# A change to a kernel

A Trainium2 kernel in raw Bass. Each change is traced through the code before it is run; then its result is given, and at the end why.

## The inputs

From the reference program:

~~~python
kernel_name = 'mk_gnn_resnorm_d2_gnn_r32_619fd0'
~~~

The reference program's inputs, by name, type and shape:

~~~text
x: float32 [3125, 128]
src: int32 [100000]
dst: int32 [100000]
edge_weight: float32 [100000]
L0_gnn_Wm: float32 [257, 128]
L0_gnn_bm: float32 [128]
L0_gnn_W1: float32 [256, 128]
L0_gnn_b1: float32 [128]
L0_gnn_W2: float32 [128, 128]
L0_gnn_b2: float32 [128]
L1_gnn_W1l: float32 [256, 128]
L1_gnn_b1l: float32 [256]
L1_gnn_W1r: float32 [256, 128]
L1_gnn_W2l: float32 [128, 256]
L1_gnn_b2l: float32 [128]
L1_gnn_W2r: float32 [128, 256]
~~~

## The kernel

This version passes the check below. Parts that the changes do not touch are left out, as marked.

~~~python
import concourse.bass as bass
from concourse import mybir
from contextlib import ExitStack
P = 128
N = 3125
F = 128
HID2 = 256
E = 100000
NT = -(-N // P)
LASTN = N - (NT - 1) * P
SB = 256
NS = -(-E // SB)
LASTE = E - (NS - 1) * SB
NG = -(-NS // 2)
BB = -(-NS // P)
BLAST = NS - (BB - 1) * P
EW = 2 * NG * SB
W = 13
COLS = NT * W
AW = N + W
AWORDS = NT * AW // 2
HR = 5
GR = 3
MR = 3
RC = 16
XG = 4
NX = -(-NT // XG)
NODST = 4095
BIG = 1.7e38
EPS = 1e-5
SLACK = 32
NBL = -(-N // 512)
STARTS = "a superbatch's first destination node, which is below N"
def size(t):
    return LASTN if t == NT - 1 else P
def last_group(t):
    return min(NG - 1, 8 * t + 9)
def turn(t):
    return NG + 2 if t == NT - 1 else last_group(t)
def supers(g):
    return range(2 * g, min(2 * g + 2, NS))
def edges(g):
    return len(supers(g)) * SB
def gnn_kernel(nc, x, src, dst, w, Wm, bm, W1, b1, W2, b2, W1lT, b1l, W1rT, W2lT, b2l, W2rT, out):
    f32, i32, bf16, f16 = mybir.dt.float32, mybir.dt.int32, mybir.dt.bfloat16, mybir.dt.float16
    ALU, ACT = mybir.AluOpType, mybir.ActivationFunctionType
    def dram(name, shape, dt=f32):
        return nc.dram_tensor(name, shape, dt, kind="Internal").ap()
# ... lines 49 to 60 left out
    with ctx:
        def sb(name, shape, dt=f32):
            return ctx.enter_context(nc.sbuf_tensor(name, shape, dt))
        def sem(name):
            return ctx.enter_context(nc.semaphore(name))
        def carve(base, *shapes):
            at, views = 0, []
            for dt, *dims in shapes:
                words = 1
                for d in dims:
                    words *= d
                words = -(-words // 2) if dt in (bf16, f16) else words
                v = base[:, at:at + words]
                v = v if dt == f32 else v.bitcast(dt)
                n = 1
                for d in dims:
                    n *= d
                v = v[:, 0:n]
                if len(dims) == 2:
                    v = v.rearrange("p (a b) -> p a b", b=dims[1])
                if len(dims) == 3:
                    v = v.rearrange("p (a b c) -> p a b c", b=dims[1], c=dims[2])
                if len(dims) == 4:
                    v = v.rearrange("p (a b c d) -> p a b c d", b=dims[1], c=dims[2], d=dims[3])
                at += words
                views.append(v)
            assert at <= base.shape[1], (at, base.shape)
            return views
        ident = sb("ident", [P, P])
        ones_b = sb("ones_b", [P, P], bf16)
        one_r = sb("one_r", [1, P])
        eps = sb("eps", [P, 1])
        scale_c = sb("scale_c", [P, NT])
        large = sb("large", [P, 1], i32)
        cols = sb("cols", [P, 5])
        b2_r = sb("b2_r", [1, F])
        ww9 = sb("ww9", [P, F], bf16)
        w1a, w1b, wc, w2 = (sb(n, [P, F]) for n in ("w1a", "w1b", "wc", "w2"))
        w1r = sb("w1r", [P, HID2])
        st = sb("st", [P, 2, 6])
        mv = sb("mv", [P, 2, 2])
        sd = sb("sd", [P, 2])
        rs = sb("rs", [P, 2])
        bm_c, b1_c, c0_c, b1l_c = cols[:, 0:1], cols[:, 1:2], cols[:, 2:3], cols[:, 3:5]
        adj_w = sb("adj_w", [P, AWORDS])
        adj = adj_w[:, :].bitcast(bf16).rearrange("p (h n) -> p h n", n=AW)
# ... lines 107 to 114 left out
            (f32, F), (f32, F), (bf16, 3, F), (bf16, 2))
        AREA = 14592
        area = sb("area", [P, AREA])
        (src_n, lo_n, key_n, key3_n, key2_n, gring, hot_l, hot_d, hot_x, S, Ub, mask, edge, sel, i_key, i_lo, i_hi, i_rel,
         aggU, xr, xTt, hasB, tmp, hT, pt, zr, scB) = carve(
            area,
            (i32, 2, NS), (f32, 2, NS), (f32, 2, NS), (bf16, 2, 2 * NG), (bf16, NS + 1),
            (f32, GR * 4, F),
# ... lines 123 to 127 left out
        x1t = hT
# ... lines 129 to 140 left out
            (i32, NT), (f32, F), (f32, F), (f32, P), (f32, F), (f32, P), (f32, 2, P), (f32, F), (f32, F), (f32, F),
            (f32, F), (f32, HID2), (f32, 2, F), (f32, 2, F), (f32, F), (f32, F))
        bank = [ctx.enter_context(nc.psum_tensor(f"bank{i}", [P, 512], f32)) for i in range(8)]
        T_BANK, U_BANK, A_BANK, M0, M1 = bank[0:2], bank[2:4], bank[4:6], bank[6], bank[7]
        clean, clean_p, consts, order = sem("clean"), sem("clean_p"), sem("consts"), sem("order")
        l_x = [sem(f"l_x{i}") for i in range(4)]
        l_src, l_dst, l_w, l_next, l_starts, l_ws, l_par, l_ww = (
# ... lines 148 to 157 left out
        landed = [sem(f"landed{i}") for i in range(GR)]
        l_mask = [sem(f"l_mask{i}") for i in range(MR)]
        l_wp = [sem(f"l_wp{i}") for i in range(MR)]
        t_ps, scanned, u_ps, ub_sb = sem("t_ps"), sem("scanned"), sem("u_ps"), sem("ub_sb")
        made, picked, ae_ps, ae_sb = sem("made"), sem("picked"), sem("ae_ps"), sem("ae_sb")
        l_xr, xr_T, xr_sb, deg_ps, scale_sb, scale_st = (
            sem(n) for n in ("l_xr", "xr_T", "xr_sb", "deg_ps", "scale_sb", "scale_st"))
        v_ps, hid_sb, o_ps, y_sb, var_sb, sd_sb = (sem(n) for n in ("v_ps", "hid_sb", "o_ps", "y_sb", "var_sb", "sd_sb"))
        x1_sb, x1_T, x1T_sb, zr_ps, zr_sb, parts_sb = (
            sem(n) for n in ("x1_sb", "x1_T", "x1T_sb", "zr_ps", "zr_sb", "parts_sb"))
# ... lines 168 to 182 left out
        IN, LANDED = 64, 32
        PE_RUN, ACT_RUN, DVE_RUN = 2 * NS, NS, 3 * NS + 1
        PE_TILE, ACT_TILE, DVE_TILE = (5, 3, 0), (4, 2, 1), (7, 2, 5)
        DVE_COUNT = 3 * NS + 5
# ... lines 187 to 199 left out
        def tiled(table, t, m):
            return table[t * P:(t + m) * P, :].rearrange("(t p) f -> p t f", p=P)
        def slots(k, off):
            return k - off if 0 <= k - off < NG else None
        def tiles(k, off):
            return [t for t in range(NT) if turn(t) + off == k]
        SLOTS = NG + 11
        PAIRS = [(t, min(2, NT - t)) for t in range(0, NT, 2)]
        def pairs_of(j):
            return [n for n, (t, m) in enumerate(PAIRS) if t // 4 == j]
        def width(j):
            return min(512, N - 512 * j)
        @block.sync
        def _(sp):
# ... lines 214 to 263 left out
            def usual():
# ... lines 265 to 270 left out
                def load_tile(t):
                    if t:
                        sp.wait_ge(y_sb, t)
                    sp.dma_start(xr[0:size(t), :], x[t * P:t * P + size(t), :]).then_inc(l_xr, 16)
                def store_scale(t):
                    k = size(t)
                    sp.wait_ge(scale_sb, t + 1)
                    sp.dma_start(scale_d[0:1, t * P:t * P + k], scB[0:1, 0:k]).then_inc(scale_st, 16)
                def store_x1(t):
                    k = size(t)
                    sp.wait_ge(x1_sb, t + 1)
                    sp.dma_start(x1_d[t * P:t * P + k, :], x1t[0:k, :]).then_inc(x1_st, 16)
                    if t < NT - 2:
                        sp.wait_ge(parts_sb, t + 1)
                        sp.dma_start(parts_d[t * P:t * P + k, :], pt[0:k, :, :].rearrange("p a f -> p (a f)")).then_inc(x1_st, 16)
                def store_zr(t):
                    k = size(t)
                    sp.wait_ge(zr_sb, t + 1)
                    sp.dma_start(zr_d.rearrange("(a p) n -> p a n", p=P)[:, :, t * P:t * P + k], zr[:, :, 0:k]).then_inc(zr_st, 16)
                for k in range(NG + 2):
                    if k < NG:
                        load_edges(k)
                    for t in tiles(k, 1):
                        load_tile(t)
                    for t in tiles(k, 8):
                        store_scale(t)
                    for t in tiles(k, 11):
                        store_x1(t)
                        store_zr(t)
                sp.wait_ge(made, NS)
                sp.wait_ge(picked, NG)
                sp.wait_ge(t_ps, NG)
                sp.wait_ge(ae_ps, NS)
                sp.wait_ge(ae_sb, NS)
                sp.wait_ge(x1_st, 32 * (NT - 2))
                for i, (a, b) in enumerate(((0, 8), (8, 16), (16, NT - 2))):
# ... lines 307 to 321 left out
                def load_zr(j):
                    if j:
                        sp.wait_ge(h1_pre, j)
                    if j == 5:
                        sp.wait_ge(zr_st, 16 * NT)
                    sp.dma_start(zrT[:, :, 0:width(j)],
                                 zr_d.rearrange("(a p) n -> p a n", p=P)[:, :, 512 * j:512 * j + width(j)]).then_inc(l_zr, 16)
# ... lines 329 to 331 left out
                def load_x1(n):
                    t, m = PAIRS[n]
                    if n >= 2:
                        sp.wait_ge(r_st, 16 * (n - 1))
                    sp.dma_start(x1g[0:size(t), n % 2, 0:m, :], rows_of(x1_d, n)).then_inc(l_x1[n % 2], 16)
                def store_r(n):
                    t, m = PAIRS[n]
                    sp.wait_ge(r_sb, n + 1)
                    sp.dma_start(rows_of(r_d, n), x1g[0:size(t), n % 2, 0:m, :]).then_inc(r_st, 16)
# ... lines 341 to 347 left out
                sp.wait_ge(zr_st, 16 * NT)
                load_x1(0)
                load_x1(1)
                for j in range(NBL + 2):
                    if j + 1 < NBL:
                        load_scale(j + 1)
                    if 0 < j < NBL:
                        load_zr(j)
                    for n in pairs_of(j - 2):
                        store_r(n)
                        if n + 2 < len(PAIRS):
                            load_x1(n + 2)
                sp.wait_ge(r_st, 16 * len(PAIRS))
                sp.wait_ge(l1_ps, NBL)
                def load_rx(t):
                    if t >= 3:
# ... lines 364 to 434 left out
        def _(act):
# ... lines 436 to 482 left out
            def usual():
                starts = []
                def adjacent(g):
                    for s in supers(g):
                        if s % RC == 0:
                            starts[:] = nc.values_load_multi_w_load_instructions(
                                d0_r[:, s:min(s + RC, NS)], engines=[mybir.EngineType.Activation], min_val=0, max_val=N - 1,
                                skip_runtime_bounds_check_because=STARTS)[1]
                        at = starts[s % RC]
                        act.wait_ge(ae_ps, s + 1)
                        if s:
                            act.wait_ge(ae_sb, s)
                        nc.scalar.copy(adj[:, :, bass.ds(at, W)], A_BANK[s % 2][:, 0:COLS].rearrange("p (h w) -> p h w", w=W))
                        nc.scalar.copy(aggU[:, bass.ds(at, W)], A_BANK[s % 2][:, 384:384 + W]).then_inc(ae_sb, 1)
                def messages(g):
                    n = edges(g)
                    act.wait_ge(u_ps, g + 1)
                    if g:
                        act.wait_ge(ae_ps, 2 * g)
                    nc.scalar.copy(Ub[:, 0:n], U_BANK[g % 2][:, 0:n]).then_inc(ub_sb, 1)
                def copy_xr(t):
                    act.wait_ge(xr_T, t + 1)
                    nc.scalar.copy(xTt[:, 0:size(t)], M0[:, 0:size(t)]).then_inc(xr_sb, 1)
                def root(t):
                    act.wait_ge(var_sb, t + 1)
                    nc.scalar.activation(sd[0:size(t), 0:1], mv[0:size(t), 0, 1:2], ACT.Sqrt, bias=eps[0:size(t), :]).then_inc(sd_sb, 1)
                def copy_x1T(t):
                    act.wait_ge(x1_T, t + 1)
                    nc.scalar.copy(xTt[:, 0:size(t)], M1[:, 256:256 + size(t)]).then_inc(x1T_sb, 1)
                def copy_zr(t):
                    act.wait_ge(zr_ps, t + 1)
                    if t:
                        act.wait_ge(zr_st, 16 * t)
                    for a in range(2):
                        last = nc.scalar.activation(zr[:, a, 0:size(t)], M1[:, a * P:a * P + size(t)], ACT.Identity, bias=b1l_c[:, a:a + 1])
                    last.then_inc(zr_sb, 1)
                for k in range(SLOTS):
                    if slots(k, 2) is not None:
                        adjacent(k - 2)
                    if slots(k, 1) is not None:
                        messages(k - 1)
                    for t in tiles(k, 3):
                        copy_xr(t)
                    for t in tiles(k, 5):
                        root(t)
                    for t in tiles(k, 6):
                        copy_x1T(t)
                    for t in tiles(k, 7):
                        copy_zr(t)
                def relu(j):
                    act.wait_ge(h1_pre, j + 1)
                    nc.scalar.activation(hB[:, :, 0:width(j)], hB[:, :, 0:width(j)], ACT.Relu).then_inc(h1_sb, 1)
                def of_pair(n, i):
                    t, m = PAIRS[n]
                    return gparts[0:size(t), t:t + m, i * F:(i + 1) * F]
                def split(n):
                    t, m = PAIRS[n]
                    k = size(t)
                    act.wait_ge(gr_ps, n + 1)
                    nc.scalar.copy(of_pair(n, 0), bank[5 + n % 3][0:k, 0:m * HID2].rearrange("p (t f) -> p t f", f=HID2)[:, :, 0:F]).then_inc(g_high, 1)
                    act.wait_ge(g_rest, n + 1)
                    nc.scalar.copy(of_pair(n, 1), gres[0:k, 0:m, :]).then_inc(g_mid, 1)
                for j in range(NBL + 2):
                    if 0 <= j - 1 < NBL:
                        relu(j - 1)
                    for n in pairs_of(j - 2):
                        split(n)
                for t in range(NT):
                    act.wait_ge(z_var, t + 1)
                    nc.scalar.activation(sd[0:size(t), t % 2:t % 2 + 1], mv[0:size(t), t % 2, 1:2], ACT.Sqrt,
                                         bias=eps[0:size(t), :]).then_inc(z_sd, 1)
            def general():
                def run(q, i):
# ... lines 556 to 644 left out
        def _(dve):
            linked = [0]
            def link(ins):
                linked[0] += 1
                ins.then_inc(order, 1)
                dve.wait_ge(order, linked[0])
# ... lines 651 to 728 left out
            def usual():
                def one_hots(g):
                    for s in supers(g):
                        if s >= HR:
                            dve.wait_ge(ae_ps, s - HR + 2)
                        r = s % HR
                        for u in range(2):
                            nc.vector.tensor_scalar(hot_l[:, r, u, :], i_lo[:, :], lo_n[:, u, s:s + 1], None, ALU.is_equal)
                            nc.vector.tensor_scalar(hot_d[:, r, u, :], i_key[:, 0:COLS], key_n[:, u, s:s + 1], None, ALU.is_equal)
                        nc.vector.tensor_tensor(hot_x[:, r, 0:NT], i_hi[:, 0:NT], key2_n[:, s:s + 1].broadcast_to([P, NT]),
                                                ALU.is_equal).then_inc(made, 1)
                def pick(g):
                    if g >= 2:
                        dve.wait_ge(ae_ps, 2 * (g - 1))
                    lasts = key3_n[:, :, 2 * g:2 * g + 2].unsqueeze(3).broadcast_to([P, 2, 2, W])
                    near = i_rel[:, 0:W].unsqueeze(1).unsqueeze(1).broadcast_to([P, 2, 2, W])
                    nc.vector.tensor_tensor(sel[:, g % 2, :, :, :], near, lasts, ALU.is_equal).then_inc(picked, 1)
                def scan(g):
                    n = edges(g)
                    dve.wait_ge(t_ps, g + 1)
                    dve.wait_ge(l_mask[g % MR], 16 * (g // MR + 1))
                    if g >= 2:
                        dve.wait_ge(u_ps, g - 1)
                    if g:
                        dve.wait_ge(scanned, g)
                    nc.vector.tensor_tensor_scan(S[:, g % 2, 0:n], mask[:, g % MR, 0:n], T_BANK[g % 2][:, 0:n],
                                                 S[:, (g + 1) % 2, 511:512] if g else 0.0, ALU.min, ALU.max).then_inc(scanned, 1)
                def degrees(t):
                    k = size(t)
                    dve.wait_ge(deg_ps, t + 1)
                    if t:
                        dve.wait_ge(scale_st, 16 * t)
                    nc.vector.tensor_scalar(hasB[:, 0:k], M1[:, 0:k], 1.0, None, ALU.min)
                    nc.vector.tensor_scalar(scB[:, 0:k], M1[:, 0:k], 1.0, None, ALU.max)
                    link(nc.vector.tensor_scalar(scale_c[0:k, t:t + 1], M1[0:k, P:P + 1], 1.0, None, ALU.max))
                    nc.vector.reciprocal(scB[:, 0:k], scB[:, 0:k])
                    nc.vector.reciprocal(scale_c[0:k, t:t + 1], scale_c[0:k, t:t + 1]).then_inc(scale_sb, 1)
                def hidden(t):
                    k = size(t)
                    dve.wait_ge(v_ps, t + 1)
                    dve.wait_ge(ae_sb, supers(last_group(t))[-1] + 1)
                    if t:
                        dve.wait_ge(x1_st, 32 * t - 16 * (t == NT - 1))
                        dve.wait_ge(x1_T, t)
                    h = tmp[:, 0:k]
                    link(nc.vector.scalar_tensor_tensor(h, M0[:, P:P + k], c0_c, hasB[:, 0:k], ALU.add, ALU.mult))
                    link(nc.vector.tensor_tensor(h, h, aggU[:, t * P:t * P + k], ALU.add))
                    link(nc.vector.tensor_tensor(h, h, M0[:, 2 * P:2 * P + k], ALU.add))
                    nc.vector.tensor_scalar(hT[:, 0:k], h, b1_c, 0.0, ALU.add, ALU.max).then_inc(hid_sb, 1)
                def normed(t):
                    k = size(t)
                    y = tmp[0:k, :]
                    dve.wait_ge(o_ps, t + 1)
                    nc.vector.tensor_tensor(y, M0[0:k, 0:F], xr[0:k, :], ALU.add).then_inc(y_sb, 1)
                    dve.wait_ge(y_sb, t + 1)
                    link(nc.vector.bn_stats(st[0:k, 0, :], y))
                    nc.vector.bn_aggr(mv[0:k, 0, :], st[0:k, 0, :]).then_inc(var_sb, 1)
                    dve.wait_ge(sd_sb, t + 1)
                    link(nc.vector.reciprocal(rs[0:k, 0:1], sd[0:k, 0:1]))
                    nc.vector.tensor_scalar(x1t[0:k, :], y, mv[0:k, 0, 0:1], rs[0:k, 0:1], ALU.subtract, ALU.mult).then_inc(x1_sb, 1)
                def three_parts(t):
                    k = size(t)
                    p, rest = (pt[0:k] if t < NT - 2 else parts[0:k, t, :].rearrange("p (a f) -> p a f", f=F)), tmp[0:k, :]
                    if t >= NT - 2:
                        dve.wait_ge(ae_ps, NS)
                    dve.wait_ge(x1_sb, t + 1)
                    link(nc.vector.tensor_copy(p[:, 0, :], x1t[0:k, :]))
                    link(nc.vector.tensor_tensor(rest, x1t[0:k, :], p[:, 0, :], ALU.subtract))
                    link(nc.vector.tensor_copy(p[:, 1, :], rest))
                    nc.vector.tensor_tensor(p[:, 2, :], rest, p[:, 1, :], ALU.subtract).then_inc(parts_sb, 1)
                for k in range(SLOTS):
                    if slots(k, 1) is not None:
                        one_hots(k - 1)
                        pick(k - 1)
                    if k < NG:
                        scan(k)
                    for t in tiles(k, 4):
                        degrees(t)
                        hidden(t)
                    for t in tiles(k, 5):
                        normed(t)
                    for t in tiles(k, 6):
                        three_parts(t)
                nc.vector.memset(b2_lr[0:1, 0:F], 0.0).then_inc(clean_p, 1)
                def mean(j):
                    n = width(j)
                    dve.wait_ge(l1_ps, j + 1)
                    dve.wait_ge(l_sc, 16 * (j + 1))
                    if j:
                        dve.wait_ge(h1_ps, j)
                    nc.vector.tensor_tensor(meanT[:, 0:n], bank[j % 3][:, 0:n], scT[:, 0:n], ALU.mult).then_inc(mean_sb, 1)
                def joined(j):
                    n = width(j)
                    dve.wait_ge(h1_ps, j + 1)
                    dve.wait_ge(l_zr, 16 * (j + 1))
                    if j:
                        dve.wait_ge(gr_ps, pairs_of(j - 1)[-1] + 1)
                    dve.wait_ge(zr_ps, NT)
                    for a in range(2):
                        last = nc.vector.tensor_tensor(hB[:, a, 0:n], bank[3 + a][:, 0:n], zrT[:, a, 0:n], ALU.add)
                    last.then_inc(h1_pre, 1)
                def split(n):
                    t, m = PAIRS[n]
                    k = size(t)
                    b = bank[5 + n % 3][0:k, 0:m * HID2].rearrange("p (t f) -> p t f", f=HID2)
                    dve.wait_ge(g_high, n + 1)
                    if n:
                        dve.wait_ge(g_sb, n)
                    nc.vector.tensor_tensor(gres[0:k, 0:m, :], b[:, :, 0:F], gparts[0:k, t:t + m, 0:F], ALU.subtract).then_inc(g_rest, 1)
                    dve.wait_ge(l_x1[n % 2], 16 * (n // 2 + 1))
                    a = x1g[0:k, n % 2, 0:m, :]
                    nc.vector.tensor_tensor(a, b[:, :, F:2 * F], a, ALU.add).then_inc(r_sb, 1)
                    dve.wait_ge(g_mid, n + 1)
                    nc.vector.tensor_tensor(gparts[0:k, t:t + m, 2 * F:3 * F], gres[0:k, 0:m, :],
                                            gparts[0:k, t:t + m, F:2 * F], ALU.subtract).then_inc(g_sb, 1)
                for j in range(NBL + 2):
                    if j < NBL:
                        mean(j)
                    if 0 <= j - 1 < NBL:
                        joined(j - 1)
                    for n in pairs_of(j - 2):
                        split(n)
                def residual(t):
                    k, i = size(t), t % 3
                    dve.wait_ge(l2_ps, t + 1)
                    dve.wait_ge(l_rx[i], 16 * (t // 3 + 1))
                    nc.vector.tensor_reduce(yv[0:k, i, :], bank[i][0:k, 0:3 * F].rearrange("p (a f) -> p f a", a=3),
                                            mybir.AxisListType.X, ALU.add).then_inc(l2_free, 1)
                    dve.wait_ge(l2_free, t + 1)
                    link(nc.vector.scalar_tensor_tensor(yv[0:k, i, :], yv[0:k, i, :], scale_c[0:k, t:t + 1], rx[0:k, i, :], ALU.mult, ALU.add))
# ... lines 859 to 969 left out
        def _(pe):
# ... lines 971 to 1030 left out
            def usual():
                def rows_T(g):
                    n, o = edges(g), T_BANK[g % 2]
                    pe.wait_ge(l_wp[g % MR], 16 * (g // MR + 1))
                    if g >= 2:
                        pe.wait_ge(scanned, g - 1)
                    nc.tensor.matmul(o[:, 0:n], ww9[0:9, :], wp9[:, g % MR, 0:n], start=True, stop=False)
                    pe.wait_ge(landed[g % GR], 64 * (g // GR) + 16 * (n // P))
                    for b in range(n // P):
                        last = nc.tensor.matmul(o[:, b * P:(b + 1) * P], gring[:, g % GR * 4 + b, :], ident[:, :],
                                                start=False, stop=b == n // P - 1)
                    last.then_inc(t_ps, 1)
                def products(g):
                    n = edges(g)
                    pe.wait_ge(scanned, g + 1)
                    if g >= 2:
                        pe.wait_ge(ub_sb, g - 1)
                    for b in range(n // P):
                        last = nc.tensor.matmul(U_BANK[g % 2][:, b * P:(b + 1) * P], S[:, g % 2, b * P:(b + 1) * P], w1b[:, :],
                                                start=True, stop=True)
                    last.then_inc(u_ps, 1)
                def adjacent(g):
                    pe.wait_ge(ub_sb, g + 1)
                    pe.wait_ge(picked, g + 1)
                    for s in supers(g):
                        o, r, q = A_BANK[s % 2], s % HR, (s - 1) % HR
                        pe.wait_ge(made, s + 1)
                        if s >= 2:
                            pe.wait_ge(ae_sb, s - 1)
                        for u in range(2):
                            b = s % 2 * 2 + u
                            nc.tensor.matmul(o[:, 384:384 + W], Ub[:, b * P:(b + 1) * P], sel[:, g % 2, u, s % 2, :],
                                             start=u == 0, stop=u == 1)
                        for u in range(2):
                            last = nc.tensor.matmul(o[:, 0:COLS], hot_l[:, r, u, :], hot_d[:, r, u, :], start=u == 0,
                                                    stop=u == 1 and s == 0)
                        if s:
                            last = nc.tensor.matmul(o[:, 0:COLS].rearrange("p (h w) -> p h w", w=W)[:, :, 0], hot_l[:, q, 1, :],
                                                    hot_x[:, q, 0:NT], start=False, stop=True)
                        last.then_inc(ae_ps, 1)
                def degrees(t):
                    k, c = size(t), t * P
                    pe.wait_ge(l_xr, 16 * (t + 1))
                    pe.wait_ge(ae_sb, supers(last_group(t))[-1] + 1)
                    if t:
                        pe.wait_ge(y_sb, t)
                        pe.wait_ge(zr_sb, t)
                    nc.tensor.transpose(M0[:, 0:k], xr[0:k, :], ident[0:k, 0:k]).then_inc(xr_T, 1)
                    for h in range(NT):
                        nc.tensor.matmul(M1[:, 0:k], ones_b[:, :], adj[:, h, c:c + k], start=h == 0, stop=h == NT - 1)
                    for h in range(NT):
                        last = nc.tensor.matmul(M1[0:k, P:P + 1], adj[:, h, c:c + k], ones_b[:, 0:1], start=h == 0, stop=h == NT - 1)
                    last.then_inc(deg_ps, 1)
                def values(t):
                    k = size(t)
                    pe.wait_ge(xr_sb, t + 1)
                    nc.tensor.matmul(M0[:, P:P + k], wc[:, :], xTt[:, 0:k], start=True, stop=True)
                    nc.tensor.matmul(M0[:, 2 * P:2 * P + k], w1a[:, :], xTt[:, 0:k], start=True, stop=True).then_inc(v_ps, 1)
                def outputs(t):
                    k = size(t)
                    pe.wait_ge(hid_sb, t + 1)
                    nc.tensor.matmul(M0[0:k, 0:F], hT[:, 0:k], w2[:, :], start=True, stop=False)
                    nc.tensor.matmul(M0[0:k, 0:F], one_r[0:1, 0:k], b2_r[0:1, :], start=False, stop=True).then_inc(o_ps, 1)
                def x1_transposed(t):
                    k = size(t)
                    pe.wait_ge(x1_sb, t + 1)
                    pe.wait_ge(scale_sb, t + 1)
                    nc.tensor.transpose(M1[:, 256:256 + k], x1t[0:k, :], ident[0:k, 0:k]).then_inc(x1_T, 1)
                def roots(t):
                    k = size(t)
                    pe.wait_ge(x1T_sb, t + 1)
                    for a in range(2):
                        last = nc.tensor.matmul(M1[:, a * P:a * P + k], w1r[:, a * P:(a + 1) * P], xTt[:, 0:k], start=True, stop=True)
                    last.then_inc(zr_ps, 1)
                def layer1(j, h0, h1):
                    n = width(j)
                    if h0 == 0 and j >= 3:
                        pe.wait_ge(mean_sb, j - 2)
                    for h in range(h0, h1):
                        k = size(h)
                        for i in range(3):
                            last = nc.tensor.matmul(bank[j % 3][:, 0:n], parts[0:k, h, i * F:(i + 1) * F], adj[0:k, h, 512 * j:512 * j + n],
                                                    start=h == 0 and i == 0, stop=h == NT - 1 and i == 2)
                    if h1 == NT:
                        last.then_inc(l1_ps, 1)
                for k in range(SLOTS):
                    for t in tiles(k, 7):
                        roots(t)
                    for t in tiles(k, 6):
                        x1_transposed(t)
                    for t in tiles(k, 5):
                        outputs(t)
                    for t in tiles(k, 4):
                        values(t)
                    for t in tiles(k, 3):
                        degrees(t)
                    if slots(k, 2) is not None:
                        adjacent(k - 2)
                    if k < NG:
                        rows_T(k)
                    if slots(k, 1) is not None:
                        products(k - 1)
                    if k == turn(NT - 1) + 4:
                        pe.wait_ge(l_parts[0], 16)
                        layer1(0, 0, 8)
                    if k == turn(NT - 1) + 5:
                        pe.wait_ge(l_parts[1], 16)
                        layer1(0, 8, 16)
                    if k == turn(NT - 1) + 6:
                        pe.wait_ge(l_parts[2], 16)
                        layer1(0, 16, NT - 2)
                pe.wait_ge(parts_sb, NT)
                layer1(0, NT - 2, NT)
                def hidden(j):
                    n = width(j)
                    pe.wait_ge(l_tail, 64)
                    pe.wait_ge(mean_sb, j + 1)
                    if j:
                        pe.wait_ge(h1_pre, j)
                    for a in range(2):
                        last = nc.tensor.matmul(bank[3 + a][:, 0:n], w1l[:, a * P:(a + 1) * P], meanT[:, 0:n], start=True, stop=True)
                    last.then_inc(h1_ps, 1)
                def out1(n):
# ... lines 1154 to 1163 left out
                        last = nc.tensor.matmul(o, one_r[0:1, 0:k], b2_lr[0:1, :], start=False, stop=True)
                    last.then_inc(gr_ps, 1)
                pe.wait_ge(zr_sb, NT)
                for j in range(NBL + 2):
                    if 0 < j < NBL:
                        layer1(j, 0, NT)
                    if 0 <= j - 1 < NBL:
                        hidden(j - 1)
                    for n in pairs_of(j - 2):
                        out1(n)
                pe.wait_ge(mean_sb, NBL)
                for t in range(NT):
                    k, c = size(t), t * P
# ... lines 1177 to 1238 left out
_INS = ["x", "src", "dst", "edge_weight", "L0_gnn_Wm", "L0_gnn_bm", "L0_gnn_W1", "L0_gnn_b1", "L0_gnn_W2", "L0_gnn_b2",
        "L1_gnn_W1l", "L1_gnn_b1l", "L1_gnn_W1r", "L1_gnn_W2l", "L1_gnn_b2l", "L1_gnn_W2r"]
_TRANSPOSED = ["L1_gnn_W1l", "L1_gnn_W1r", "L1_gnn_W2l", "L1_gnn_W2r"]
def kernel(**inputs):
# ... lines 1243 to 1248 left out
    for name in _INS:
# ... lines 1250 to 1252 left out
        args.append(nc.dram_tensor(f"in_{name}_dram", a.shape, _mybir.dt.from_np(a.dtype), kind="ExternalInput").ap())
    args.append(nc.dram_tensor("out_0_dram", (N, F), _mybir.dt.float32, kind="ExternalOutput").ap())
# ... lines 1255 to 1258 left out
~~~

## The check

Each version is built for the chip and then run in the instruction-level simulator with its race detector on. The run must end, and the outputs must be finite and agree with the reference within bounds. A version can fail by a data race, a semaphore race, a deadlock, NaN or inf, wrong values, a read of memory that it has not written, or a refusal by the build. The simulator fills memory that was never written with NaN and refuses most reads of bytes that still belong to an earlier tile. The race detector takes semaphore waits and drains, with what follows from them, as order. Queue order serves between TensorE's matmuls and transposes, except in the row-tile case below; on another engine it does not order a compute instruction's write after an earlier compute instruction's read, whatever the distance. It also counts as data races, when nothing orders them, two engines on one PSUM bank and 32-partition quadrant, reads included; two matmuls from different row tiles of one tiling mode into one bank and quadrant; and two Pool instructions in which different Q7 cores both read or both write the same 16 partitions, the cores being counted from each operand's start partition. A wait on an engine's compute instruction covers its earlier compute instructions. Most reads of SBUF or PSUM bytes last written under another tensor's name are refused, padding included.

## Change 1, to the kernel above

~~~diff
--- before.py
+++ after.py
@@ -36,7 +36,7 @@
 def last_group(t):
     return min(NG - 1, 8 * t + 9)
 def turn(t):
-    return NG + 2 if t == NT - 1 else last_group(t)
+    return NG + 5 if t == NT - 1 else last_group(t)
 def supers(g):
     return range(2 * g, min(2 * g + 2, NS))
 def edges(g):
@@ -115,8 +115,8 @@
             (f32, F), (f32, F), (bf16, 3, F), (bf16, 2))
         AREA = 14592
         area = sb("area", [P, AREA])
-        (src_n, lo_n, key_n, key3_n, key2_n, gring, hot_l, hot_d, hot_x, S, Ub, mask, edge, sel, i_key, i_lo, i_hi, i_rel,
-         aggU, xr, xTt, hasB, tmp, hT, pt, zr, scB) = carve(
+        (src_n, lo_n, key_n, key3_n, key2_n, gring, hot_l, hot_d, hot_x, S, St, mask, edge, sel, i_key, i_lo, i_hi, i_rel,
+         aggT, xr, xTt, hasB, tmp, hT, pt, zr, scB) = carve(
             area,
             (i32, 2, NS), (f32, 2, NS), (f32, 2, NS), (bf16, 2, 2 * NG), (bf16, NS + 1),
             (f32, GR * 4, F),
@@ -141,7 +141,7 @@
             (i32, NT), (f32, F), (f32, F), (f32, P), (f32, F), (f32, P), (f32, 2, P), (f32, F), (f32, F), (f32, F),
             (f32, F), (f32, HID2), (f32, 2, F), (f32, 2, F), (f32, F), (f32, F))
         bank = [ctx.enter_context(nc.psum_tensor(f"bank{i}", [P, 512], f32)) for i in range(8)]
-        T_BANK, U_BANK, A_BANK, M0, M1 = bank[0:2], bank[2:4], bank[4:6], bank[6], bank[7]
+        T_BANK, S_BANK, A_BANK, M0, M1 = bank[0:2], bank[2:4], bank[4:6], bank[6], bank[7]
         clean, clean_p, consts, order = sem("clean"), sem("clean_p"), sem("consts"), sem("order")
         l_x = [sem(f"l_x{i}") for i in range(4)]
         l_src, l_dst, l_w, l_next, l_starts, l_ws, l_par, l_ww = (
@@ -158,10 +158,10 @@
         landed = [sem(f"landed{i}") for i in range(GR)]
         l_mask = [sem(f"l_mask{i}") for i in range(MR)]
         l_wp = [sem(f"l_wp{i}") for i in range(MR)]
-        t_ps, scanned, u_ps, ub_sb = sem("t_ps"), sem("scanned"), sem("u_ps"), sem("ub_sb")
+        t_ps, scanned, sT_ps, st_sb = sem("t_ps"), sem("scanned"), sem("sT_ps"), sem("st_sb")
         made, picked, ae_ps, ae_sb = sem("made"), sem("picked"), sem("ae_ps"), sem("ae_sb")
-        l_xr, xr_T, xr_sb, deg_ps, scale_sb, scale_st = (
-            sem(n) for n in ("l_xr", "xr_T", "xr_sb", "deg_ps", "scale_sb", "scale_st"))
+        l_xr, xr_sb, deg_ps, scale_sb, scale_st = (
+            sem(n) for n in ("l_xr", "xr_sb", "deg_ps", "scale_sb", "scale_st"))
         v_ps, hid_sb, o_ps, y_sb, var_sb, sd_sb = (sem(n) for n in ("v_ps", "hid_sb", "o_ps", "y_sb", "var_sb", "sd_sb"))
         x1_sb, x1_T, x1T_sb, zr_ps, zr_sb, parts_sb = (
             sem(n) for n in ("x1_sb", "x1_T", "x1T_sb", "zr_ps", "zr_sb", "parts_sb"))
@@ -203,7 +203,7 @@
             return k - off if 0 <= k - off < NG else None
         def tiles(k, off):
             return [t for t in range(NT) if turn(t) + off == k]
-        SLOTS = NG + 11
+        SLOTS = NG + 5 + 12
         PAIRS = [(t, min(2, NT - t)) for t in range(0, NT, 2)]
         def pairs_of(j):
             return [n for n, (t, m) in enumerate(PAIRS) if t // 4 == j]
@@ -287,15 +287,16 @@
                     k = size(t)
                     sp.wait_ge(zr_sb, t + 1)
                     sp.dma_start(zr_d.rearrange("(a p) n -> p a n", p=P)[:, :, t * P:t * P + k], zr[:, :, 0:k]).then_inc(zr_st, 16)
-                for k in range(NG + 2):
+                for k in range(NG + 5):
                     if k < NG:
                         load_edges(k)
                     for t in tiles(k, 1):
                         load_tile(t)
                     for t in tiles(k, 8):
                         store_scale(t)
-                    for t in tiles(k, 11):
+                    for t in tiles(k, 13):
                         store_x1(t)
+                    for t in tiles(k, 15):
                         store_zr(t)
                 sp.wait_ge(made, NS)
                 sp.wait_ge(picked, NG)
@@ -348,12 +349,11 @@
                 sp.wait_ge(zr_st, 16 * NT)
                 load_x1(0)
                 load_x1(1)
-                for j in range(NBL + 2):
+                for j in range(NBL + 1):
                     if j + 1 < NBL:
                         load_scale(j + 1)
-                    if 0 < j < NBL:
-                        load_zr(j)
-                    for n in pairs_of(j - 2):
+                        load_zr(j + 1)
+                    for n in pairs_of(j - 1):
                         store_r(n)
                         if n + 2 < len(PAIRS):
                             load_x1(n + 2)
@@ -493,42 +493,41 @@
                         if s:
                             act.wait_ge(ae_sb, s)
                         nc.scalar.copy(adj[:, :, bass.ds(at, W)], A_BANK[s % 2][:, 0:COLS].rearrange("p (h w) -> p h w", w=W))
-                        nc.scalar.copy(aggU[:, bass.ds(at, W)], A_BANK[s % 2][:, 384:384 + W]).then_inc(ae_sb, 1)
+                        nc.scalar.copy(aggT[:, bass.ds(at, W)], A_BANK[s % 2][:, 384:384 + W]).then_inc(ae_sb, 1)
                 def messages(g):
                     n = edges(g)
-                    act.wait_ge(u_ps, g + 1)
+                    act.wait_ge(sT_ps, g + 1)
                     if g:
                         act.wait_ge(ae_ps, 2 * g)
-                    nc.scalar.copy(Ub[:, 0:n], U_BANK[g % 2][:, 0:n]).then_inc(ub_sb, 1)
+                    nc.scalar.copy(St[:, 0:n], S_BANK[g % 2][:, 0:n]).then_inc(st_sb, 1)
                 def copy_xr(t):
-                    act.wait_ge(xr_T, t + 1)
-                    nc.scalar.copy(xTt[:, 0:size(t)], M0[:, 0:size(t)]).then_inc(xr_sb, 1)
+                    act.wait_ge(deg_ps, t + 1)
+                    nc.scalar.copy(xTt[:, 0:size(t)], M1[:, 256:256 + size(t)]).then_inc(xr_sb, 1)
                 def root(t):
                     act.wait_ge(var_sb, t + 1)
                     nc.scalar.activation(sd[0:size(t), 0:1], mv[0:size(t), 0, 1:2], ACT.Sqrt, bias=eps[0:size(t), :]).then_inc(sd_sb, 1)
                 def copy_x1T(t):
                     act.wait_ge(x1_T, t + 1)
-                    nc.scalar.copy(xTt[:, 0:size(t)], M1[:, 256:256 + size(t)]).then_inc(x1T_sb, 1)
+                    nc.scalar.copy(xTt[:, 0:size(t)], M0[:, 384:384 + size(t)]).then_inc(x1T_sb, 1)
                 def copy_zr(t):
                     act.wait_ge(zr_ps, t + 1)
                     if t:
                         act.wait_ge(zr_st, 16 * t)
                     for a in range(2):
-                        last = nc.scalar.activation(zr[:, a, 0:size(t)], M1[:, a * P:a * P + size(t)], ACT.Identity, bias=b1l_c[:, a:a + 1])
+                        last = nc.scalar.activation(zr[:, a, 0:size(t)], M0[:, a * P:a * P + size(t)], ACT.Identity, bias=b1l_c[:, a:a + 1])
                     last.then_inc(zr_sb, 1)
                 for k in range(SLOTS):
-                    if slots(k, 2) is not None:
-                        adjacent(k - 2)
                     if slots(k, 1) is not None:
                         messages(k - 1)
+                        adjacent(k - 1)
+                    for t in tiles(k, 11):
+                        copy_zr(t)
+                    for t in tiles(k, 10):
+                        copy_x1T(t)
+                    for t in tiles(k, 7):
+                        root(t)
                     for t in tiles(k, 3):
                         copy_xr(t)
-                    for t in tiles(k, 5):
-                        root(t)
-                    for t in tiles(k, 6):
-                        copy_x1T(t)
-                    for t in tiles(k, 7):
-                        copy_zr(t)
                 def relu(j):
                     act.wait_ge(h1_pre, j + 1)
                     nc.scalar.activation(hB[:, :, 0:width(j)], hB[:, :, 0:width(j)], ACT.Relu).then_inc(h1_sb, 1)
@@ -542,10 +541,10 @@
                     nc.scalar.copy(of_pair(n, 0), bank[5 + n % 3][0:k, 0:m * HID2].rearrange("p (t f) -> p t f", f=HID2)[:, :, 0:F]).then_inc(g_high, 1)
                     act.wait_ge(g_rest, n + 1)
                     nc.scalar.copy(of_pair(n, 1), gres[0:k, 0:m, :]).then_inc(g_mid, 1)
-                for j in range(NBL + 2):
-                    if 0 <= j - 1 < NBL:
-                        relu(j - 1)
-                    for n in pairs_of(j - 2):
+                for j in range(NBL + 1):
+                    if j < NBL:
+                        relu(j)
+                    for n in pairs_of(j - 1):
                         split(n)
                 for t in range(NT):
                     act.wait_ge(z_var, t + 1)
@@ -748,44 +747,43 @@
                     dve.wait_ge(t_ps, g + 1)
                     dve.wait_ge(l_mask[g % MR], 16 * (g // MR + 1))
                     if g >= 2:
-                        dve.wait_ge(u_ps, g - 1)
+                        dve.wait_ge(sT_ps, g - 1)
                     if g:
                         dve.wait_ge(scanned, g)
                     nc.vector.tensor_tensor_scan(S[:, g % 2, 0:n], mask[:, g % MR, 0:n], T_BANK[g % 2][:, 0:n],
                                                  S[:, (g + 1) % 2, 511:512] if g else 0.0, ALU.min, ALU.max).then_inc(scanned, 1)
                 def degrees(t):
                     k = size(t)
-                    dve.wait_ge(deg_ps, t + 1)
+                    dve.wait_ge(xr_sb, t + 1)
                     if t:
                         dve.wait_ge(scale_st, 16 * t)
                     nc.vector.tensor_scalar(hasB[:, 0:k], M1[:, 0:k], 1.0, None, ALU.min)
-                    nc.vector.tensor_scalar(scB[:, 0:k], M1[:, 0:k], 1.0, None, ALU.max)
-                    link(nc.vector.tensor_scalar(scale_c[0:k, t:t + 1], M1[0:k, P:P + 1], 1.0, None, ALU.max))
-                    nc.vector.reciprocal(scB[:, 0:k], scB[:, 0:k])
-                    nc.vector.reciprocal(scale_c[0:k, t:t + 1], scale_c[0:k, t:t + 1]).then_inc(scale_sb, 1)
+                    link(nc.vector.tensor_scalar(scB[:, 0:k], M1[:, 0:k], 1.0, None, ALU.max))
+                    nc.vector.reciprocal(scB[:, 0:k], scB[:, 0:k]).then_inc(scale_sb, 1)
                 def hidden(t):
                     k = size(t)
                     dve.wait_ge(v_ps, t + 1)
-                    dve.wait_ge(ae_sb, supers(last_group(t))[-1] + 1)
                     if t:
                         dve.wait_ge(x1_st, 32 * t - 16 * (t == NT - 1))
                         dve.wait_ge(x1_T, t)
                     h = tmp[:, 0:k]
                     link(nc.vector.scalar_tensor_tensor(h, M0[:, P:P + k], c0_c, hasB[:, 0:k], ALU.add, ALU.mult))
-                    link(nc.vector.tensor_tensor(h, h, aggU[:, t * P:t * P + k], ALU.add))
                     link(nc.vector.tensor_tensor(h, h, M0[:, 2 * P:2 * P + k], ALU.add))
                     nc.vector.tensor_scalar(hT[:, 0:k], h, b1_c, 0.0, ALU.add, ALU.max).then_inc(hid_sb, 1)
-                def normed(t):
+                def stats(t):
                     k = size(t)
                     y = tmp[0:k, :]
                     dve.wait_ge(o_ps, t + 1)
+                    nc.vector.tensor_copy(scale_c[0:k, t:t + 1], M1[0:k, P:P + 1])
                     nc.vector.tensor_tensor(y, M0[0:k, 0:F], xr[0:k, :], ALU.add).then_inc(y_sb, 1)
                     dve.wait_ge(y_sb, t + 1)
                     link(nc.vector.bn_stats(st[0:k, 0, :], y))
                     nc.vector.bn_aggr(mv[0:k, 0, :], st[0:k, 0, :]).then_inc(var_sb, 1)
+                def normed(t):
+                    k = size(t)
                     dve.wait_ge(sd_sb, t + 1)
                     link(nc.vector.reciprocal(rs[0:k, 0:1], sd[0:k, 0:1]))
-                    nc.vector.tensor_scalar(x1t[0:k, :], y, mv[0:k, 0, 0:1], rs[0:k, 0:1], ALU.subtract, ALU.mult).then_inc(x1_sb, 1)
+                    nc.vector.tensor_scalar(x1t[0:k, :], tmp[0:k, :], mv[0:k, 0, 0:1], rs[0:k, 0:1], ALU.subtract, ALU.mult).then_inc(x1_sb, 1)
                 def three_parts(t):
                     k = size(t)
                     p, rest = (pt[0:k] if t < NT - 2 else parts[0:k, t, :].rearrange("p (a f) -> p a f", f=F)), tmp[0:k, :]
@@ -797,18 +795,19 @@
                     link(nc.vector.tensor_copy(p[:, 1, :], rest))
                     nc.vector.tensor_tensor(p[:, 2, :], rest, p[:, 1, :], ALU.subtract).then_inc(parts_sb, 1)
                 for k in range(SLOTS):
-                    if slots(k, 1) is not None:
-                        one_hots(k - 1)
-                        pick(k - 1)
                     if k < NG:
+                        one_hots(k)
+                        pick(k)
                         scan(k)
+                    for t in tiles(k, 9):
+                        three_parts(t)
+                    for t in tiles(k, 8):
+                        normed(t)
+                    for t in tiles(k, 6):
+                        stats(t)
                     for t in tiles(k, 4):
                         degrees(t)
                         hidden(t)
-                    for t in tiles(k, 5):
-                        normed(t)
-                    for t in tiles(k, 6):
-                        three_parts(t)
                 nc.vector.memset(b2_lr[0:1, 0:F], 0.0).then_inc(clean_p, 1)
                 def mean(j):
                     n = width(j)
@@ -841,12 +840,11 @@
                     dve.wait_ge(g_mid, n + 1)
                     nc.vector.tensor_tensor(gparts[0:k, t:t + m, 2 * F:3 * F], gres[0:k, 0:m, :],
                                             gparts[0:k, t:t + m, F:2 * F], ALU.subtract).then_inc(g_sb, 1)
-                for j in range(NBL + 2):
+                for j in range(NBL + 1):
                     if j < NBL:
                         mean(j)
-                    if 0 <= j - 1 < NBL:
-                        joined(j - 1)
-                    for n in pairs_of(j - 2):
+                        joined(j)
+                    for n in pairs_of(j - 1):
                         split(n)
                 def residual(t):
                     k, i = size(t), t % 3
@@ -1038,19 +1036,18 @@
                     pe.wait_ge(landed[g % GR], 64 * (g // GR) + 16 * (n // P))
                     for b in range(n // P):
                         last = nc.tensor.matmul(o[:, b * P:(b + 1) * P], gring[:, g % GR * 4 + b, :], ident[:, :],
-                                                start=False, stop=b == n // P - 1)
+                                                start=False, stop=b == n // P - 1, is_transpose=True)
                     last.then_inc(t_ps, 1)
                 def products(g):
                     n = edges(g)
                     pe.wait_ge(scanned, g + 1)
                     if g >= 2:
-                        pe.wait_ge(ub_sb, g - 1)
+                        pe.wait_ge(st_sb, g - 1)
                     for b in range(n // P):
-                        last = nc.tensor.matmul(U_BANK[g % 2][:, b * P:(b + 1) * P], S[:, g % 2, b * P:(b + 1) * P], w1b[:, :],
-                                                start=True, stop=True)
-                    last.then_inc(u_ps, 1)
+                        last = nc.tensor.transpose(S_BANK[g % 2][:, b * P:(b + 1) * P], S[:, g % 2, b * P:(b + 1) * P], ident[:, :])
+                    last.then_inc(sT_ps, 1)
                 def adjacent(g):
-                    pe.wait_ge(ub_sb, g + 1)
+                    pe.wait_ge(st_sb, g + 1)
                     pe.wait_ge(picked, g + 1)
                     for s in supers(g):
                         o, r, q = A_BANK[s % 2], s % HR, (s - 1) % HR
@@ -1059,7 +1056,7 @@
                             pe.wait_ge(ae_sb, s - 1)
                         for u in range(2):
                             b = s % 2 * 2 + u
-                            nc.tensor.matmul(o[:, 384:384 + W], Ub[:, b * P:(b + 1) * P], sel[:, g % 2, u, s % 2, :],
+                            nc.tensor.matmul(o[:, 384:384 + W], St[:, b * P:(b + 1) * P], sel[:, g % 2, u, s % 2, :],
                                              start=u == 0, stop=u == 1)
                         for u in range(2):
                             last = nc.tensor.matmul(o[:, 0:COLS], hot_l[:, r, u, :], hot_d[:, r, u, :], start=u == 0,
@@ -1074,33 +1071,32 @@
                     pe.wait_ge(ae_sb, supers(last_group(t))[-1] + 1)
                     if t:
                         pe.wait_ge(y_sb, t)
-                        pe.wait_ge(zr_sb, t)
-                    nc.tensor.transpose(M0[:, 0:k], xr[0:k, :], ident[0:k, 0:k]).then_inc(xr_T, 1)
                     for h in range(NT):
                         nc.tensor.matmul(M1[:, 0:k], ones_b[:, :], adj[:, h, c:c + k], start=h == 0, stop=h == NT - 1)
-                    for h in range(NT):
-                        last = nc.tensor.matmul(M1[0:k, P:P + 1], adj[:, h, c:c + k], ones_b[:, 0:1], start=h == 0, stop=h == NT - 1)
-                    last.then_inc(deg_ps, 1)
+                    nc.tensor.transpose(M1[:, 256:256 + k], xr[0:k, :], ident[0:k, 0:k]).then_inc(deg_ps, 1)
                 def values(t):
                     k = size(t)
                     pe.wait_ge(xr_sb, t + 1)
+                    if t:
+                        pe.wait_ge(zr_sb, t)
                     nc.tensor.matmul(M0[:, P:P + k], wc[:, :], xTt[:, 0:k], start=True, stop=True)
-                    nc.tensor.matmul(M0[:, 2 * P:2 * P + k], w1a[:, :], xTt[:, 0:k], start=True, stop=True).then_inc(v_ps, 1)
+                    nc.tensor.matmul(M0[:, 2 * P:2 * P + k], w1a[:, :], xTt[:, 0:k], start=True, stop=False)
+                    nc.tensor.matmul(M0[:, 2 * P:2 * P + k], w1b[:, :], aggT[:, t * P:t * P + k], start=False, stop=True).then_inc(v_ps, 1)
                 def outputs(t):
                     k = size(t)
                     pe.wait_ge(hid_sb, t + 1)
                     nc.tensor.matmul(M0[0:k, 0:F], hT[:, 0:k], w2[:, :], start=True, stop=False)
-                    nc.tensor.matmul(M0[0:k, 0:F], one_r[0:1, 0:k], b2_r[0:1, :], start=False, stop=True).then_inc(o_ps, 1)
+                    nc.tensor.matmul(M0[0:k, 0:F], one_r[0:1, 0:k], b2_r[0:1, :], start=False, stop=True)
+                    nc.tensor.matmul(M1[0:k, P:P + 1], scB[0:1, 0:k], one_r[0:1, 0:1], start=True, stop=True).then_inc(o_ps, 1)
                 def x1_transposed(t):
                     k = size(t)
                     pe.wait_ge(x1_sb, t + 1)
-                    pe.wait_ge(scale_sb, t + 1)
-                    nc.tensor.transpose(M1[:, 256:256 + k], x1t[0:k, :], ident[0:k, 0:k]).then_inc(x1_T, 1)
+                    nc.tensor.transpose(M0[:, 384:384 + k], x1t[0:k, :], ident[0:k, 0:k]).then_inc(x1_T, 1)
                 def roots(t):
                     k = size(t)
                     pe.wait_ge(x1T_sb, t + 1)
                     for a in range(2):
-                        last = nc.tensor.matmul(M1[:, a * P:a * P + k], w1r[:, a * P:(a + 1) * P], xTt[:, 0:k], start=True, stop=True)
+                        last = nc.tensor.matmul(M0[:, a * P:a * P + k], w1r[:, a * P:(a + 1) * P], xTt[:, 0:k], start=True, stop=True)
                     last.then_inc(zr_ps, 1)
                 def layer1(j, h0, h1):
                     n = width(j)
@@ -1114,33 +1110,38 @@
                     if h1 == NT:
                         last.then_inc(l1_ps, 1)
                 for k in range(SLOTS):
-                    for t in tiles(k, 7):
+                    if slots(k, 1) is not None:
+                        products(k - 1)
+                    if k < NG:
+                        rows_T(k)
+                    if slots(k, 1) is not None:
+                        adjacent(k - 1)
+                    for t in tiles(k, 10):
                         roots(t)
-                    for t in tiles(k, 6):
+                    for t in tiles(k, 9):
                         x1_transposed(t)
                     for t in tiles(k, 5):
                         outputs(t)
-                    for t in tiles(k, 4):
+                    for t in tiles(k, 3):
                         values(t)
-                    for t in tiles(k, 3):
+                    for t in tiles(k, 2):
                         degrees(t)
-                    if slots(k, 2) is not None:
-                        adjacent(k - 2)
-                    if k < NG:
-                        rows_T(k)
-                    if slots(k, 1) is not None:
-                        products(k - 1)
-                    if k == turn(NT - 1) + 4:
+                    if k == NG + 4:
                         pe.wait_ge(l_parts[0], 16)
                         layer1(0, 0, 8)
-                    if k == turn(NT - 1) + 5:
+                    if k == NG + 7:
                         pe.wait_ge(l_parts[1], 16)
                         layer1(0, 8, 16)
-                    if k == turn(NT - 1) + 6:
+                    if k == NG + 9:
                         pe.wait_ge(l_parts[2], 16)
                         layer1(0, 16, NT - 2)
+                    if k == NG + 11:
+                        layer1(1, 0, 12)
+                    if k == NG + 13:
+                        layer1(1, 12, NT - 2)
                 pe.wait_ge(parts_sb, NT)
                 layer1(0, NT - 2, NT)
+                layer1(1, NT - 2, NT)
                 def hidden(j):
                     n = width(j)
                     pe.wait_ge(l_tail, 64)
@@ -1164,12 +1165,12 @@
                         last = nc.tensor.matmul(o, one_r[0:1, 0:k], b2_lr[0:1, :], start=False, stop=True)
                     last.then_inc(gr_ps, 1)
                 pe.wait_ge(zr_sb, NT)
-                for j in range(NBL + 2):
-                    if 0 < j < NBL:
-                        layer1(j, 0, NT)
-                    if 0 <= j - 1 < NBL:
-                        hidden(j - 1)
-                    for n in pairs_of(j - 2):
+                for j in range(NBL + 1):
+                    if j + 2 < NBL:
+                        layer1(j + 2, 0, NT)
+                    if j < NBL:
+                        hidden(j)
+                    for n in pairs_of(j - 1):
                         out1(n)
                 pe.wait_ge(mean_sb, NBL)
                 for t in range(NT):
~~~

### Trace

1. Hunks in order.
- `turn(24)` moves from NG+2 to NG+5.
- Renames: Ub becomes St, aggU becomes aggT, U_BANK becomes S_BANK, u_ps becomes sT_ps, ub_sb becomes st_sb. xr_T is dropped.
- SLOTS becomes NG+17.
- SP: loop to NG+5, store_x1 at offset 13, store_zr at 15; tail loop one step shorter with load_zr(j+1).
- ACT: adjacent at offset 1; xr copied from M1, x1T and zr from M0; offsets 3, 7, 10, 11; relu one step earlier.
- DVE: one-hots and pick at offset 0; scale_c copied out of M1; normed split into stats and normed; offsets 4, 6, 8, 9; joined(j) right after mean(j).
- PE: row transposes with `is_transpose=True`; S transposed instead of multiplied by w1b; w1b applied in values; a scB column into M1; M0/M1 roles changed; layer1(1) started early; tail loop shorter.

2. Numbers: NS=391, NG=196, NT=25, NBL=7. turn(0)=9, turn(22)=185, turn(23)=193, turn(24)=201, so all tiles are 8 slots apart. SLOTS=213. The largest offset, 11 for tile 24, gives 212, inside the loop. SP's loop ends at slot 200: store_x1(22) is at 198 and store_zr(22) at 200, while tile 23 falls at 206 and 208. `sp.wait_ge(x1_st, 32 * (NT - 2))` wants 736 = 23·32, which tiles 0 to 22 supply. store_scale(23) at 201 and load_tile(24) at 202 stay outside the loop, as they did (201 and 199 against an end of 197).

3. Edge pipeline, group k. DVE slot k: one_hots for s=2k+1 waits ae_ps 2k-2, the end of group k-2, which PE issues in slot k-1. hot slot s%5 held super s-5, last read as `q` by super s-4, and that wait covers it. pick(k) waits ae_ps 2(k-1), also group k-2. scan(k) needs t_ps k+1 from PE slot k. PE slot k first runs products(k-1), which needs scanned k (DVE slot k-1), then rows_T(k), then adjacent(k-1) needing st_sb k. ACT's messages(k-1) needs sT_ps k and ae_ps 2(k-1), both already issued, then runs adjacent(k-1). No cycle. At k=196 only super 390 is left; it has 256 columns and one supers entry, handled by edges(g).

4. Does the reformulation compute the same thing? Formerly Ub = S_blockᵀ·w1b and agg = Ubᵀ·sel. Now St = S_blockᵀ, aggT = Stᵀ·sel, and values adds w1bᵀ·aggT to w1aᵀ·xTt. These are algebraically equal, and a node without edges gets zeros either way. S fed a matmul with w1b (f32) before, so it matches ident and the f32 bank in the transpose. St's dtype line is left out; its layout did not change.

5. `is_transpose=True` with `start=False` follows the ww9·wp9 matmul in the same bank. Is the partial sum overwritten? The Trainium skill's PSUM page says that transposes of 1- or 2-byte elements never accumulate and clear the bits. gring is declared f32 in `(f32, GR * 4, F)`, and the page separates the fp32 transpose, which set the bits in the measurement. Its statement that only the narrow form never adds implies that the fp32 one adds where the bit is set. The first matmul set the bits over o[:,0:n]. The operand order, data as lhsT and ident as rhs, is in.T@identity as the tensor engine page gives it. This closes towards accumulation, by inference; it is the least firm line of the change.

6. M0 for a tile with turn T.
- values (T+3) waits `zr_sb, t`, so copy_zr(t-1), also at T+3 on ACT and before copy_xr there, has left M0.
- DVE hidden reads after v_ps; PE outputs waits hid_sb; DVE stats reads after o_ps.
- x1_transposed (T+9) waits x1_sb, issued after stats. copy_x1T reads after x1_T, roots waits x1T_sb, copy_zr reads after zr_ps.
At each hand-over one engine owns the bank. Columns 384 to 511 fit. The 2P group starts after the P group closed, and its second matmul has start=False with bits set by the w1a one.

7. M1. PE degrees(t) waits y_sb t; stats(t-1) issues the scale_c copy from M1 before the y_sb instruction, and a wait covers earlier ones of the engine. ACT copies columns 256 on after deg_ps. DVE degrees waits xr_sb, so ACT and DVE do not meet in the bank. PE outputs writes column 128 after hid_sb, which follows every DVE read. Is scB final there? The reciprocal precedes hid_sb on DVE, so yes. Row 0 of scB times one_r[0,0] gives the inverse degree per node, with shapes [1,k]x[1,1] to [k,1]. degrees(t+1) rewrites scB after stats(t) waited o_ps and after scale_st, so both readers are done. outputs for tile 24 has k=53, within bounds.

8. SBUF reuse. xTt: copy_xr(t) waits deg_ps t+1, and PE issues roots(t-1) before degrees(t) in the same slot T+2 (203 for tiles 23 and 24), so the old reader is covered. tmp: stats writes, normed reads, three_parts writes at T+9, hidden(t+1) at T+12; y_sb, sd_sb and x1_sb waits plus links order them. mv reaches normed through var_sb, ACT and sd_sb. hT/x1t: hidden(t+1) waits x1_st and x1_T; normed follows o_ps.

9. aggT is now read by PE without its own ae_sb wait. degrees(t), earlier on PE, waits `ae_sb, supers(last_group(t))[-1] + 1`. ACT's later windows could touch the tile only if a later superbatch starts before the tile's end; adj's identical columns are read under that same condition by degrees, and aggT and adj share every window. The line that tests the condition is left out. w1b is a tensor of its own, so its later reader meets no overlay.

10. Deadlock through SP: DVE hidden(t) in slot T+4 needs store_x1(t-1) in SP slot T+5, so SP must pass load_edges(T+5). With rings of three that would need scan and rows of group T+2, already done in slot T+2. load_edges is partly left out. copy_zr(t) at T+11 needs store_zr(t-1) from slot T+7.

11. PE waits l_parts[0] at slot 200, before tile 24's degrees at 203. SP's parts loads come directly after the x1_st wait, whose last supplier is tile 22. SP's own slot 200 needs zr_sb 23, from ACT slot 196 and PE slot 195. No dependence on PE past 200 is visible. The remaining order of tiles 23 and 24 on SP is left out.

12. layer1(1) at slots 207 and 209 writes bank[1], formerly T_BANK[1]; products(195) waited scanned 196, so its reader is gone. Rows 0 to 11 and 12 to 22 lie in the parts loaded by slot 205. Banks 0 and 1 keep separate accumulation groups, and rows 23 and 24 follow parts_sb 25. l1_ps counts 1, 2, then layer1(2) to layer1(6); layer1(3) at j=1 waits mean_sb 1.

13. Tail. j=1: PE runs layer1(3), hidden(1), out1(0) and out1(1). DVE runs mean(1), joined(1) waiting gr_ps 2, then split(0), split(1). Banks 5 and 6 need no earlier split, so gr_ps 2 arrives. At j=2 out1(3) reuses bank 5 after split(0), finished at j=1. SP load_zr(j+1) waits h1_pre j+1, from joined(j), and x1 for pairs of j-1 was loaded one iteration earlier. At j=7 pair 12 is handled everywhere. `zr_st` 400 precedes the later zr loads.

14. Weighing: semaphore counts, bank ownership and slot order all close. The riskiest new access is the fp32 transpose accumulating into T_BANK, closed by the f32 declaration and the PSUM page's limit of the never-adds rule to narrow elements; were that inference wrong, wrong values would follow. The next risk is PE's later read of aggT, closed by the ae_sb wait in degrees. The forecast is a pass.

Verdict before the run: it passes the check (chance of passing: 77 in 100).

### Result

The version passed the check.

## Why change 1 passed

A near version failed with a data race:

~~~text
PsumBankConflict: PSUM bank conflict (core 0): Activation READ(bank7) and the earlier DVE READ(bank7) both use PSUM bank 7, partitions 0-31, and nothing orders them: the earlier instruction is DVE instruction #2775 and engine Activation is only synchronized with DVE instructions through #2773.
Prior Instruction I-18181 : DVE TensorScalarPtr out=[dt.float32@area_set+14449:[[14592, 128], [1, 128]]] in=[dt.float32@bank7_set:[[512, 128], [1, 128]], 1] op0=AluOpType.max reverse0=False op1=AluOpType.bypass reverse1=False apply_transpose=False is_tensor_scalar_addr=False is_scalar_tensor_tensor=False is_tensor_tensor_scan=False negate_second_output=False  update:S[order]++1
[cut]
~~~

From that version to this one:

~~~diff
--- before.py
+++ after.py
@@ -161,6 +161,6 @@
         t_ps, scanned, sT_ps, st_sb = sem("t_ps"), sem("scanned"), sem("sT_ps"), sem("st_sb")
         made, picked, ae_ps, ae_sb = sem("made"), sem("picked"), sem("ae_ps"), sem("ae_sb")
-        l_xr, xr_T, xr_sb, deg_ps, scale_sb, scale_st = (
-            sem(n) for n in ("l_xr", "xr_T", "xr_sb", "deg_ps", "scale_sb", "scale_st"))
+        l_xr, xr_sb, deg_ps, scale_sb, scale_st = (
+            sem(n) for n in ("l_xr", "xr_sb", "deg_ps", "scale_sb", "scale_st"))
         v_ps, hid_sb, o_ps, y_sb, var_sb, sd_sb = (sem(n) for n in ("v_ps", "hid_sb", "o_ps", "y_sb", "var_sb", "sd_sb"))
         x1_sb, x1_T, x1T_sb, zr_ps, zr_sb, parts_sb = (
@@ -502,5 +502,5 @@
                     nc.scalar.copy(St[:, 0:n], S_BANK[g % 2][:, 0:n]).then_inc(st_sb, 1)
                 def copy_xr(t):
-                    act.wait_ge(xr_T, t + 1)
+                    act.wait_ge(deg_ps, t + 1)
                     nc.scalar.copy(xTt[:, 0:size(t)], M1[:, 256:256 + size(t)]).then_inc(xr_sb, 1)
                 def root(t):
@@ -755,5 +755,5 @@
                 def degrees(t):
                     k = size(t)
-                    dve.wait_ge(deg_ps, t + 1)
+                    dve.wait_ge(xr_sb, t + 1)
                     if t:
                         dve.wait_ge(scale_st, 16 * t)
@@ -1072,8 +1072,7 @@
                     if t:
                         pe.wait_ge(y_sb, t)
-                    nc.tensor.transpose(M1[:, 256:256 + k], xr[0:k, :], ident[0:k, 0:k]).then_inc(xr_T, 1)
                     for h in range(NT):
-                        last = nc.tensor.matmul(M1[:, 0:k], ones_b[:, :], adj[:, h, c:c + k], start=h == 0, stop=h == NT - 1)
-                    last.then_inc(deg_ps, 1)
+                        nc.tensor.matmul(M1[:, 0:k], ones_b[:, :], adj[:, h, c:c + k], start=h == 0, stop=h == NT - 1)
+                    nc.tensor.transpose(M1[:, 256:256 + k], xr[0:k, :], ident[0:k, 0:k]).then_inc(deg_ps, 1)
                 def values(t):
                     k = size(t)
~~~

The version holds because one engine at a time owns bank 7 (`M1`) for each tile. The easiest place to break was the xr hand-over, since the transposed xr now shares `M1` with the degree sums.

PE writes the sums and then transposes xr, and only that transpose increments `deg_ps`. ACT copies after `act.wait_ge(deg_ps, t + 1)` and increments `xr_sb`. DVE `degrees` starts after `dve.wait_ge(xr_sb, t + 1)`. PE's column write at `M1[0:k, P:P + 1]` waits `hid_sb`, and DVE copies that column after `o_ps`.

In the near version ACT waited `xr_T`, raised before the degree matmuls, and DVE waited `deg_ps`, so nothing put ACT's copy before DVE's reads. The message names the max `TensorScalarPtr` reading bank7, whose form and `order` update match the `scB` instruction, and an Activation read of bank7, likely `copy_xr`. ACT's old wait also left PE's degree matmuls free to write the bank during that copy; the printed message does not show that pair.

The deciding rule is in the PSUM page and the message: two engines may not touch one bank and quadrant at once, two reads included. The page measures this as a collision on trn2. Neither version was run on a chip.

The trace in hindsight. Step 7 decided it: "DVE degrees waits xr_sb, so ACT and DVE do not meet in the bank" is exactly the line the near version lacks. One false phrase there: `hid_sb` "follows every DVE read". The `scale_c` copy in `stats` reads `M1` afterwards, guarded by `o_ps`, as step 6's pattern would require.

The slot numbers recount correctly: 391 superbatches, 196 groups, 213 slots, last tile at 201.

Step 5 inferred that the fp32 transpose accumulates with `start=False`; the pass settles this for the simulator only. Steps 4, 9, 10 and 11 rested partly on left-out lines (dtypes of `S` and `St`, the superbatch starts, `load_edges`, the order of tiles 23 and 24 on SP); the pass leaves no failure there for this input.

To carry over. When a change moves a copy's source into a PSUM bank that another engine also reads, check that the two readers are chained by a semaphore, not merely each placed after a TensorE write.
